# Mamba-style state-space mixer with convolution and gating, then a gated MLP

A Trainium2 kernel in raw Bass, and a series of changes to it. Each change is traced through the code, then its result is given.

The mixer phase runs 8 blocks of 128 tokens per batch row, each split into two 64-token steps, and the MLP phase follows. Within a block PE normalises nothing itself but transposes the inputs, projects ten events through the two `ps_proj` banks, and computes the chunked recurrence in `ps_x`, `ps_y` and `ps_tok`. ACT evacuates PSUM and evaluates Silu, Exp and the squares, DVE does the masks, the convolution taps after the first, state updates and residual sums, Pool does the differences and scales, and SP issues most of the DMAs. Each engine runs its own in-order queue, and only semaphore counts order one engine against another. Most buffers exist once, so a wait often protects both the data that is read and the bank or buffer that is overwritten.

## The inputs

The reference program's inputs, by name, type and shape:

~~~text
L0_attn_hidden_states: float32 [2, 1024, 512]
L0_attn_residual: float32 [2, 512, 512]
L0_attn_W_in: float32 [512, 2368]
L0_attn_conv_w: float32 [1280, 4]
L0_attn_conv_b: float32 [1280]
L0_attn_A_log: float32 [64]
L0_attn_D: float32 [64]
L0_attn_dt_bias: float32 [64]
L0_attn_norm_w: float32 [1024]
L0_attn_W_out: float32 [1024, 512]
L0_attn_mup_vector: float32 [2368]
L0_ffn_gate_w: float32 [1408, 512]
L0_ffn_up_w: float32 [1408, 512]
L0_ffn_down_w: float32 [512, 1408]
L0_ffn_gate_s: float32 [1408]
L0_ffn_up_s: float32 [1408]
L0_ffn_down_s: float32 [512]
~~~

## The kernel

This version passes the check below. Parts that the changes do not touch are left out, as marked.

~~~python
import concourse.bass as bass
from concourse import mybir
from contextlib import ExitStack
import numpy as np
F32 = mybir.dt.float32
F32R = mybir.dt.float32r
I32 = mybir.dt.int32
I16 = mybir.dt.int16
ACT = mybir.ActivationFunctionType
ALU = mybir.AluOpType
P = 128
BATCH, LEN, HID = 2, 1024, 512
D_SSM, STATE, HEADS, TAPS = 1024, 128, 64, 4
HEAD = D_SSM // HEADS
INTER = 1408
EPS = 1e-5
BLOCKS = LEN // P
TOK = BATCH * P
KT = HID // P
ZT = D_SSM // P
CT = ZT + 2
PT = ZT + CT + 1
COLS = PT * P
Q = 64
STEPS = P // Q
GROUPS = 4
GH = HEADS // GROUPS
RING = GROUPS
LOWEST = -104.0
EVENTS = 10
PIECES = EVENTS + ZT // 2
DT_AT = 2 * D_SSM + 2 * STATE
AHEAD = 1
LOGN = 12
FOLDS = (ZT // 2, ZT // 4, ZT // 8)
C_MUP, C_CW, C_CB, C_D, C_NW, C_DTB, C_ALOG = 0, PT, PT + 4 * CT, PT + 5 * CT, PT + 5 * CT + ZT, PT + 5 * CT + 2 * ZT, PT + 5 * CT + 2 * ZT + 1
C_N = C_ALOG + 1
MT = INTER // P
BT = 512
NB = BATCH * LEN // BT
TT = BT // P
LOW_PARTS = 12
# ... lines 43 to 47 left out
class Handover:
    def __init__(self, nc, ctx, x1_dram, gate_w, up_w, down_w):
        def sb(ctx, name, shape, dt=F32):
            return ctx.enter_context(nc.sbuf_tensor(name, shape, dt))
        def sem(name):
            return ctx.enter_context(nc.semaphore(name))
# ... lines 54 to 89 left out
def mixer_phase(nc, x, w_in, w_out, packed, cum_dram, whole_dram, x1_dram, mlp_packed, down_s, hand):
    with ExitStack() as ctx:
        def sb(name, shape, dt=F32):
            return ctx.enter_context(nc.sbuf_tensor(name, shape, dt))
        def sem(name):
            return ctx.enter_context(nc.semaphore(name))
# ... lines 96 to 126 left out
        def pb(name, banks=1):
            return ctx.enter_context(nc.psum_tensor(name, [P, 512 * banks], F32))
# ... lines 129 to 133 left out
        DT, CUM, RUN, TO_END = range(4)
# ... lines 135 to 183 left out
        LANDED_PAD, LANDED_Z, LANDED_RING, EARLY, LANDED_XRES = 3, 5, 5 + RING, EVENTS + 1, EVENTS + 2
# ... lines 185 to 191 left out
        CONV_ORDER = [ZT, ZT + 1] + list(range(ZT))
        N_TAPS = CT * (TAPS - 1)
# ... lines 194 to 199 left out
        def half(b):
            return slice(b * Q, (b + 1) * Q)
        def cx_step(m, j):
            return cx[:, m, BATCH * j:BATCH * (j + 1), :].rearrange("p b t -> p (b t)")
        block = ctx.enter_context(nc.Block())
        @block.sync
        def _(sp):
# ... lines 207 to 234 left out
            def load_cums(i, j, g, opening=False):
                if not opening:
                    sp.wait_ge(ring_free, GROUPS * (STEPS * i + j - 1) + g + 1)
                for b in range(BATCH):
                    src = cum_dram[bass.ds(i, 1), j, b * HEADS + g * GH:b * HEADS + (g + 1) * GH, :].rearrange("a h t -> a (h t)")
                    sp.dma_start(ring[half(b), g, :, :].rearrange(flat),
                                 src.to_broadcast([Q, GH * Q])).then_inc(ring_in[g], 16)
            def load_res(i, j, first):
                if first:
                    sp.wait_ge(lo_made, LANDED_XRES)
                else:
                    sp.wait_ge(x1_out[j], 32 * i)
# ... lines 247 to 256 left out
            def body(i, first, last):
                if not first:
                    store_x1(i - 1, 0)
                load_res(i, 0, first)
                for g in range(GROUPS):
                    load_cums(i, 1, g)
                if not first:
                    store_x1(i - 1, 1)
                load_res(i, 1, first)
                if i + 2 < BLOCKS:
                    load_x(i + 2)
                if not last:
                    store_cum(i + 1)
                    store_whole(i + 1)
                    sp.wait_ge(cum_out, 32 * i + 64)
                    for g in range(GROUPS):
                        load_cums(i + 1, 0, g)
                    load_whole(i + 1, False)
            load_x(1)
            store_cum(0)
            store_whole(0)
            sp.wait_ge(lo_made, LANDED_RING)
            sp.wait_ge(cum_out, 32)
            for g in range(GROUPS):
# ... lines 281 to 285 left out
            body(BLOCKS - 1, False, True)
            sp.wait_ge(projected, EVENTS * BLOCKS)
            sp.dma_start(hand.xin[:], hand.x1_by_block[0]).then_inc(hand.x_in, 16)
            for k in range(KT):
# ... lines 290 to 299 left out
        def _(pool):
# ... lines 301 to 331 left out
            pool.tensor_scalar(neg_a[:], neg_a[:], -1.0, None, ALU.mult).then_inc(a_negated, 1)
            pool.wait_ge(lo_made, LANDED_PAD)
            pool.memset(xpad[:], 0.0).then_inc(zeroed, 1)
            pool.memset(state[:], 0.0).then_inc(zeroed, 1)
            def diff(i, j, g):
                c = STEPS * i + j
                pool.wait_ge(ring_in[g], 32 * (c + 1))
                pool.wait_ge(tokd_kept, c + 1)
                own = tokd[:, j, CUM, g * GH:(g + 1) * GH].unsqueeze(2).to_broadcast([P, GH, Q])
                pool.tensor_tensor(ring[:, g, :, :], own, ring[:, g, :, :], ALU.subtract).then_inc(diffed, 1)
# ... lines 342 to 355 left out
            def rms_scale(c, j):
                pool.wait_ge(gvar_made, c + 1)
                pool.tensor_tensor(gvar[:, j:j + 1], gvar[:, j:j + 1], eps[:, 0:1], ALU.add).then_inc(gvar_eps, 1)
                pool.wait_ge(gvar_eps, c + 1)
                pool.tensor_tensor(rs[:, j:j + 1], gvar[:, j:j + 1], minus_half[:, 0:1], ALU.pow).then_inc(rs_made, 1)
            def body(i, first, last):
                for j in range(STEPS):
                    c = STEPS * i + j
                    opening, closing = first and j == 0, last and j == 1
                    if j == 0 and not last:
                        norm_scale(i + 1)
                        normalise(i + 1)
                    if not opening:
                        fold_squares(c - 1)
                    if not closing:
                        fade_state(i, j)
                    if not opening:
                        rms_scale(c - 1, 1 - j)
                    if not closing:
                        for g in range(GROUPS):
                            diff(i + j, 1 - j, g)
# ... lines 377 to 391 left out
        def _(act):
# ... lines 393 to 403 left out
            def norm_hi(j, b):
                act.wait_ge(xn_turned, 2 * j + b + 1)
                act.activation(xn_hi[:, :, b * P:(b + 1) * P], ps_proj[b][:].rearrange("p (k t) -> p k t", k=KT),
                               ACT.Copy).then_inc(xn_hi_made, 1)
            def evacuate(j, e):
                act.wait_ge(projected, EVENTS * j + e + 1)
                if e == 0:
                    act.wait_ge(dt_made, j)
                    for made, part, f in ((dt_abs, dt_e, ACT.Abs), (evacuated, dt_v, ACT.Relu)):
                        for b in range(BATCH):
                            r = slice(b * HEADS, (b + 1) * HEADS)
                            last = act.activation(part[r, :], ps_proj[0][r, b * P:(b + 1) * P], f,
                                                  bias=consts[r, C_DTB:C_DTB + 1], scale=consts[r, C_MUP + PT - 1:C_MUP + PT])
                        last.then_inc(made, 1)
                    act.wait_ge(dt_abs, j + 1)
                    act.activation(dt_e[:], dt_e[:], ACT.Exp, scale=-1.0).then_inc(dt_exp, 1)
                    act.wait_ge(dt_exp, j + 1)
                    act.wait_ge(cum_made, j)
                    act.activation(dt_p[:], dt_e[:], ACT.Copy, scale=log_c[-1]).then_inc(soft_step, 1)
                    return
                if e == 1:
                    act.wait_ge(halo_kept, j)
                if e == 6:
                    act.wait_ge(gate_made, STEPS * j)
                for h, m in enumerate(event_tiles(e)):
                    src = ps_proj[e % 2][:, h * TOK:(h + 1) * TOK].rearrange("p (b t) -> p b t", b=BATCH)
                    if m < ZT:
                        made = act.activation(sz[:, m, :, :], src, ACT.Silu, scale=col(C_MUP + m))
                    else:
                        steps = cin[:, m - ZT, :, TAPS - 1:].rearrange("p (j b) t -> p b j t", b=BATCH)
                        made = act.activation(steps, src.rearrange("p b (j t) -> p b j t", j=STEPS), ACT.Copy, scale=col(C_MUP + m))
                made.then_inc(evacuated, 1)
            def make_run(i):
# ... lines 437 to 439 left out
                act.wait_ge(tokd_turned, STEPS * i)
                act.activation(dts[:, RUN, :], dts[:, CUM, :], ACT.Exp).then_inc(run_made, 1)
                for j in range(STEPS):
                    at = (j + 1) * Q - 1
                    made = act.activation(dts[:, TO_END, half(j)], dts[:, CUM, half(j)], ACT.Exp, scale=-1.0,
                                          bias=dts[:, CUM, at:at + 1])
                made.then_inc(to_end_made, 1)
            def first_taps(j, tiles):
                lo, hi = min(tiles), max(tiles) + 1
                act.wait_ge(evacuated, EVENTS * j + (2 if lo >= ZT else 3 + lo // 2))
                act.activation(cin[:, lo:hi, BATCH:, 0:TAPS - 1], cin[:, lo:hi, 0:BATCH, Q:], ACT.Copy).then_inc(halo_in, 1)
                if lo >= ZT:
                    act.wait_ge(tok_turned, STEPS * j)
                    act.wait_ge(carry_made, STEPS * j)
                else:
                    act.wait_ge(x_turned, STEPS * j)
                    act.wait_ge(skip_made, STEPS * j)
                act.wait_ge(halo_in, (CT // 2) * j + CONV_ORDER.index(lo) // 2 + 1)
                for m in tiles:
                    act.activation(cx[:, m, :, :], cin[:, m, :, 0:Q], ACT.Identity, bias=col(C_CB + m),
                                   scale=col(C_CW + 4 * m)).then_inc(tap_first, 1)
            def conv_silu(j, tiles):
                for m in tiles:
                    act.wait_ge(tap_made, N_TAPS * j + tap_at(m, TAPS - 1) + 1)
                    act.activation(cx[:, m, :, :], cx[:, m, :, :], ACT.Silu).then_inc(conv_made, 1)
            def keep_halo(j):
                act.wait_ge(tap_made, N_TAPS * (j + 1))
                act.activation(cin[:, :, 0:BATCH, 0:TAPS - 1], cin[:, :, BATCH:, Q:], ACT.Copy).then_inc(halo_kept, 1)
# ... lines 468 to 470 left out
            def keep_tokd(i, j):
                c = STEPS * i + j
                act.wait_ge(tokd_turned, c + 1)
                act.activation(tokd[:, j, :, :].rearrange("p n h -> p (n h)"), ps_tokd, ACT.Copy).then_inc(tokd_kept, 1)
            def clamp(c, g):
                act.wait_ge(diffed, GROUPS * c + g + 1)
                act.activation(ring[:, g, :, :], ring[:, g, :, :], ACT.Relu).then_inc(clamped, 1)
            def fade(c, g):
                act.wait_ge(clamped, GROUPS * c + g + 1)
                act.activation(ring[:, g, :, :], ring[:, g, :, :], ACT.Exp, scale=-1.0).then_inc(faded, 1)
            def make_skip(i, j):
                act.wait_ge(conv_made, CT * (i + 1))
                act.wait_ge(y_made, STEPS * i + j)
                for m in range(ZT):
                    made = act.activation(skip[:, m, :], cx_step(m, j), ACT.Copy, scale=col(C_D + m))
                made.then_inc(skip_made, 1)
# ... lines 487 to 490 left out
            def square(c):
                act.wait_ge(g_split, c + 1)
                act.wait_ge(ss_made, c)
                act.activation(sq[:].rearrange("p m (b t) -> p m b t", b=BATCH), ps_y_by_tile, ACT.Square).then_inc(squared, 1)
            def mean_square(c, j):
                act.wait_ge(ss_made, c + 1)
                act.wait_ge(rs_made, c)
                act.activation(gvar[:, j:j + 1], ps_ss, ACT.Copy, scale=1.0 / D_SSM).then_inc(gvar_made, 1)
            def store_x1(i, j):
                act.wait_ge(x1_made, STEPS * i + j + 1)
                for b in range(BATCH):
                    act.dma_start(x1_by_step[STEPS * i + j, b, :, :], xres[half(b), j, :]).then_inc(x1_out[j], 16)
            def body(i, first, last):
# ... lines 504 to 515 left out
                if not first:
                    evacuate(i, 6)
                    evacuate(i, 7)
                else:
                    for n in range(EARLY, PIECES):
                        weight_hi(n)
                    act.wait_ge(lo_made, PIECES)
                make_skip(i, 0)
                evacuate(i, 8)
                keep_tokd(i, 1)
                evacuate(i, 9)
                if not last:
                    norm_hi(i + 1, 0)
                    norm_hi(i + 1, 1)
                if not first:
                    mean_square(c - 1, 1)
                gate_hi(c)
                if not last:
                    evacuate(i + 1, 0)
                c = STEPS * i + 1
                keep_tok(c)
                clamp(c, 0)
                square(c - 1)
                clamp(c, 1)
                fade(c, 0)
                if not last:
                    evacuate(i + 1, 1)
                clamp(c, 2)
                fade(c, 1)
                clamp(c, 3)
                fade(c, 2)
                fade(c, 3)
                if not last:
                    evacuate(i + 1, 2)
                    first_taps(i + 1, CONV_ORDER[0:2])
                make_skip(i, 1)
                if not last:
                    first_taps(i + 1, CONV_ORDER[2:4])
                    evacuate(i + 1, 3)
                    first_taps(i + 1, CONV_ORDER[4:6])
                    make_run(i + 1)
                    evacuate(i + 1, 4)
                    first_taps(i + 1, CONV_ORDER[6:8])
                    conv_silu(i + 1, CONV_ORDER[0:4])
                    evacuate(i + 1, 5)
                    first_taps(i + 1, CONV_ORDER[8:10])
                    conv_silu(i + 1, CONV_ORDER[4:8])
                mean_square(c - 1, 0)
                if not last:
                    conv_silu(i + 1, CONV_ORDER[8:10])
                    keep_halo(i + 1)
                    keep_tokd(i + 1, 0)
                gate_hi(c)
            weight_hi(0)
            weight_hi(1)
            norm_hi(0, 0)
            norm_hi(0, 1)
            for n in range(2, 6):
                weight_hi(n)
            act.wait_ge(zeroed, 7)
            evacuate(0, 0)
            evacuate(0, 1)
            first_taps(0, CONV_ORDER[0:2])
            weight_hi(6)
            evacuate(0, 2)
            first_taps(0, CONV_ORDER[2:4])
            weight_hi(7)
            make_run(0)
            evacuate(0, 3)
            first_taps(0, CONV_ORDER[4:6])
            weight_hi(8)
            evacuate(0, 4)
            first_taps(0, CONV_ORDER[6:8])
            conv_silu(0, CONV_ORDER[0:2])
            weight_hi(9)
            evacuate(0, 5)
            first_taps(0, CONV_ORDER[8:10])
            conv_silu(0, CONV_ORDER[2:4])
            weight_hi(10)
            act.wait_ge(lo_made, LANDED_Z)
            evacuate(0, 6)
            conv_silu(0, CONV_ORDER[4:6])
            evacuate(0, 7)
            conv_silu(0, CONV_ORDER[6:10])
            keep_halo(0)
            keep_tokd(0, 0)
            body(0, True, False)
            for i in range(1, BLOCKS - 1):
                body(i, False, False)
            body(BLOCKS - 1, False, True)
            c = STEPS * BLOCKS - 1
            store_x1(BLOCKS - 1, 0)
# ... lines 608 to 617 left out
        def _(dve):
            def weight_lo(n):
                dve.wait_ge(hi_made, n + 1)
                hi, lo, raw = piece(n)
                if n < EVENTS:
                    dve.tensor_tensor(lo, raw, hi, ALU.subtract).then_inc(lo_made, 1)
                    return
                for k in range(2):
                    made = dve.scalar_tensor_tensor(lo[:, k, :], raw[:, k, :], col(C_NW + 2 * (n - EVENTS) + k),
                                                    hi[:, k, :], ALU.mult, ALU.subtract)
                made.then_inc(lo_made, 1)
            def norm_stats(j):
                dve.wait_ge(x_in, 16 * j + 16)
                for b in range(BATCH):
                    dve.bn_stats(stats[:, b, :], xin[:, b, :]).then_inc(stats_made, 1)
                dve.wait_ge(stats_made, 2 * j + 2)
                dve.sem_inc(stats_seen, 1)
                for b in range(BATCH):
                    dve.bn_aggr(moments[:, b, :], stats[:, b, :]).then_inc(moments_made, 1)
# ... lines 637 to 644 left out
            def make_dt(j, opening=False):
                dve.wait_ge(soft_step, LOGN * (j + 1))
                if not opening:
                    dve.wait_ge(tokd_turned, STEPS * j)
                dve.tensor_tensor(dts[:, DT, :], dt_v[:], dt_p[:], ALU.add).then_inc(dt_made, 1)
            def make_d(j):
                dve.wait_ge(dt_made, j + 1)
                dve.tensor_scalar(dt_p[:], dts[:, DT, :], neg_a[:], LOWEST, ALU.mult, ALU.max).then_inc(d_made, 1)
            def make_cum(j, opening=False):
# ... lines 654 to 657 left out
            def weigh_to_end(j):
                dve.wait_ge(to_end_made, j + 1)
                dve.tensor_tensor(dts[:, TO_END, :], dts[:, TO_END, :], dts[:, DT, :], ALU.mult).then_inc(end_weighed, 1)
            def conv_tap(j, tiles, k):
                for m in tiles:
# ... lines 663 to 671 left out
            def mask_cb(c):
                dve.wait_ge(tok_kept, c + 1)
                if c == 0:
                    dve.wait_ge(filled, 4)
                dve.tensor_tensor(ps_cb, ps_cb, causal[:], ALU.mult).then_inc(cb_made, 1)
            by_pair = xpad[:].rearrange("p (q o) d -> p q (o d)", o=2)
            PAIR = HEADS // 2
# ... lines 679 to 689 left out
            def make_xpad(i, j):
                c = STEPS * i + j
                dve.wait_ge(x_turned, c + 1)
                dve.wait_ge(tokd_kept, c + 1)
                dve.wait_ge(ring_free, GROUPS * c)
                for odd in range(2):
                    dve.tensor_tensor(xpad_half(odd), by_head_half(ps_x[:], odd), pick(tokd[:, j, DT, :], odd),
                                      ALU.mult).then_inc(xpad_made, 1)
            def make_xw(i, j):
                c = STEPS * i + j
                dve.wait_ge(update_made, 2 * c)
                dve.tensor_tensor(xw[:].rearrange(by_head, d=HEAD), ps_x[:].rearrange(by_head, d=HEAD), spread_heads(j, TO_END),
                                  ALU.mult).then_inc(xw_made, 1)
            def scale_carry(i, j):
                c = STEPS * i + j
# ... lines 705 to 708 left out
            def mix(c, g):
                dve.wait_ge(faded, GROUPS * c + g + 1)
                dve.wait_ge(cb_made, c + 1)
                dve.tensor_tensor(ring[:, g, :, :], ring[:, g, :, :], ps_cb.unsqueeze(1).to_broadcast([P, GH, Q]),
                                  ALU.mult).then_inc(mixed, 1)
            def update_state(c, h):
                dve.wait_ge(update_made, 2 * c + h + 1)
                dve.wait_ge(state_faded, c + 1)
                s = state[:, :, h * 512:(h + 1) * 512]
                dve.tensor_tensor(s, s, ps_x[:].rearrange("p (b n) -> p b n", b=BATCH), ALU.add).then_inc(state_made, 1)
            def make_y(c):
                dve.wait_ge(ring_free, GROUPS * (c + 1))
                dve.wait_ge(skip_made, c + 1)
                dve.tensor_tensor(ps_y_by_tile, ps_y_by_tile, skip[:].rearrange("p m (b t) -> p m b t", b=BATCH),
                                  ALU.add).then_inc(y_made, 1)
            def gate(i, j):
                dve.wait_ge(y_made, STEPS * i + j + 1)
                dve.wait_ge(evacuated, EVENTS * i + EVENTS)
                dve.tensor_tensor(ps_y_by_tile, ps_y_by_tile, sz[:, :, :, half(j)], ALU.mult).then_inc(gate_made, 1)
            def gate_lo(c):
                dve.wait_ge(g_hi_made, c + 1)
                dve.tensor_tensor(g_lo[:].rearrange("p m (b t) -> p m b t", b=BATCH), ps_y_by_tile,
                                  g_hi[:].rearrange("p m (b t) -> p m b t", b=BATCH), ALU.subtract).then_inc(g_split, 1)
            def make_x1(c):
                i, j = divmod(c, STEPS)
                dve.wait_ge(out_made, c + 1)
                dve.wait_ge(rs_made, c + 1)
                dve.wait_ge(xres_in[j], 32 * i + 32)
                dve.scalar_tensor_tensor(xres[:, j, :], ps_out[:], rs[:, j:j + 1], xres[:, j, :],
                                         ALU.mult, ALU.add).then_inc(x1_made, 1)
            def body(i, first, last):
                c = STEPS * i
                if not first:
                    gate_lo(c - 1)
                    make_x1(c - 2)
                if not last:
                    norm_stats(i + 1)
                mask_cb(c)
                make_xpad(i, 0)
                make_xw(i, 0)
                mix(c, 0)
                scale_carry(i, 0)
                for g in range(1, GROUPS):
                    mix(c, g)
                if first:
                    for n in range(EARLY, PIECES):
                        weight_lo(n)
                update_state(c, 0)
                if not last:
                    norm_lo(i + 1, 0)
                    norm_lo(i + 1, 1)
                update_state(c, 1)
                make_y(c)
                gate(i, 0)
                c = STEPS * i + 1
                gate_lo(c - 1)
                if last:
                    make_x1(c - 2)
                    mask_cb(c)
                    make_xpad(i, 1)
                    make_xw(i, 1)
                    mix(c, 0)
                    scale_carry(i, 1)
                    for g in range(1, GROUPS):
                        mix(c, g)
                    mlp_stats()
# ... lines 775 to 779 left out
                if not first:
                    make_x1(c - 2)
                mask_cb(c)
                soft(i + 1, 1)
# ... lines 784 to 787 left out
                scale_carry(i, 1)
                for g in range(1, GROUPS):
                    mix(c, g)
                for n in range(3, LOGN):
                    soft(i + 1, n)
                make_dt(i + 1)
                make_d(i + 1)
                make_cum(i + 1)
                conv_taps(i + 1, CONV_ORDER[0:2])
                conv_taps(i + 1, CONV_ORDER[2:4])
                update_state(c, 0)
                conv_taps(i + 1, CONV_ORDER[4:6])
                weigh_to_end(i + 1)
                conv_taps(i + 1, CONV_ORDER[6:8])
                conv_taps(i + 1, CONV_ORDER[8:10])
                update_state(c, 1)
                make_y(c)
                gate(i, 1)
            def low_halves_max(at, raw):
                low = raw.bitcast(I16).rearrange("p (n half) -> p n half", half=2)[:, :, 0]
                dve.tensor_reduce(hand.low_max[:, at:at + 1], low, mybir.AxisListType.X, ALU.max,
                                  apply_absolute_value=True).then_inc(hand.low_max_made, 1)
            def gate_low_max():
                for k in range(KT):
                    dve.wait_ge(hand.gate_in, 16 * KT)
                    low_halves_max(k, hand.wg[:, k, :])
            def up_low_max():
                for k in range(KT):
                    dve.wait_ge(hand.up_in, 16 * KT)
                    low_halves_max(KT + k, hand.wu[:, k, :])
                dve.wait_ge(hand.low_max_made, 2 * KT)
# ... lines 819 to 833 left out
            def mlp_norm_lo(t):
                dve.wait_ge(hand.xhi_made, t + 1)
                dve.tensor_tensor(hand.xn_lo[:, :, t * P:(t + 1) * P], ps_proj[t % 2][:].rearrange("p (k t) -> p k t", k=KT),
                                  hand.xn_hi[:, :, t * P:(t + 1) * P], ALU.subtract).then_inc(hand.split, 1)
            norm_stats(0)
            weight_lo(0)
            dve.wait_ge(rstd_made, 1)
# ... lines 841 to 855 left out
            conv_taps(0, CONV_ORDER[0:2])
            weight_lo(6)
            weigh_to_end(0)
            conv_taps(0, CONV_ORDER[2:4])
            weight_lo(7)
            conv_taps(0, CONV_ORDER[4:6])
            weight_lo(8)
            conv_taps(0, CONV_ORDER[6:8])
            conv_taps(0, CONV_ORDER[8:10])
            weight_lo(9)
            weight_lo(10)
            dve.wait_ge(zeroed, 9)
            body(0, True, False)
            for i in range(1, BLOCKS - 1):
                body(i, False, False)
            body(BLOCKS - 1, False, True)
            gate_lo(STEPS * BLOCKS - 1)
            make_x1(STEPS * BLOCKS - 2)
            for t in range(TT):
                mlp_norm_lo(t)
            up_low_max()
            make_x1(STEPS * BLOCKS - 1)
            dve.wait_ge(hand.low_in, 16)
            dve.tensor_reduce(hand.low_any[:, 0:1], hand.low_row[:, 0, :], mybir.AxisListType.X, ALU.max,
                              apply_absolute_value=True).then_inc(hand.low_any_made, 1)
        @block.tensor
        def _(pe):
            def turn_xn(j, b, opening=False):
                pe.wait_ge(xn_made, 2 * j + b + 1)
                if not opening:
                    pe.wait_ge(evacuated, EVENTS * j - 1 + b)
                for k in range(KT):
                    made = pe.transpose(ps_proj[b][:, k * P:(k + 1) * P], xin[:, b, k * P:(k + 1) * P], eye[:])
                made.then_inc(xn_turned, 1)
            def project(j, e, halves=(0, 1)):
                tiles = event_tiles(e)
                for h in halves[:len(tiles)]:
                    if h == 0 and e < 2:
                        pe.wait_ge(xn_split, 2 * j + 2)
                    elif h == 0:
                        pe.wait_ge(evacuated, EVENTS * j + e - 1)
                    m = tiles[h]
                    out = ps_proj[e % 2][:, h * TOK:(h + 1) * TOK]
                    cols = slice(m * P, (m + 1) * P)
                    for k in range(KT):
                        pe.matmul(out, win_hi[:, k, cols], xn_hi[:, k, :], start=(k == 0), stop=False)
                        pe.matmul(out, win_hi[:, k, cols], xn_lo[:, k, :], start=False, stop=False)
                        made = pe.matmul(out, win_lo[:, k, cols], xn_hi[:, k, :], start=False, stop=(k == KT - 1))
                    if m == tiles[-1]:
                        made.then_inc(projected, 1)
            def turn_tokd(i, j):
                c = STEPS * i + j
                pe.wait_ge(end_weighed, i + 1)
                pe.wait_ge(tokd_kept, c)
                if j == 1:
                    pe.wait_ge(mixed, GROUPS * c)
                elif c >= 2:
                    pe.wait_ge(gvar_made, c - 1)
                for n in range(4):
                    for b in range(BATCH):
                        made = pe.matmul(ps_tokd[half(b), n * HEADS:(n + 1) * HEADS], dts[half(b), n, half(j)], eye[half(b), half(b)],
                                         start=True, stop=True)
                made.then_inc(tokd_turned, 1)
            def turn_tok(i, j):
                c = STEPS * i + j
                pe.wait_ge(conv_made, CT * i + 2)
                pe.wait_ge(tokd_kept, c + 1)
                if c >= 2:
                    pe.wait_ge(gvar_made, c - 1)
                pe.transpose(ps_tok[:, 0:P], cx_step(ZT, j), eye[:])
                for b in range(BATCH):
                    made = pe.matmul(ps_tok[half(b), P:P + Q], cx[:, ZT, BATCH * j + b, :], cx[:, ZT + 1, BATCH * j + b, :], start=True, stop=True)
                made.then_inc(tok_turned, 1)
            def turn_x(i, j):
                c = STEPS * i + j
                pe.wait_ge(conv_made, CT * (i + 1))
                pe.wait_ge(state_made, STEPS * c)
                for m in range(ZT):
                    made = pe.transpose(ps_x[:, m * P:(m + 1) * P], cx_step(m, j), eye[:])
                made.then_inc(x_turned, 1)
            def carry(i, j):
                c = STEPS * i + j
                pe.wait_ge(xpad_made, 2 * c + 2)
                pe.wait_ge(xw_made, c + 1)
                for h in range(2):
                    for b in range(BATCH):
                        made = pe.matmul(ps_x[half(b), h * 512:(h + 1) * 512], cx[:, ZT + 1, BATCH * j + b, :],
                                         state[:, b, h * 512:(h + 1) * 512], start=True, stop=True)
                made.then_inc(carry_made, 1)
            def add_carry(c):
                pe.wait_ge(carry_scaled, c + 1)
                pe.wait_ge(squared, c)
                for m in range(ZT):
                    for b in range(BATCH):
                        made = pe.matmul(ps_y[:, b * 512 + m * Q:b * 512 + (m + 1) * Q], rows[half(b), m * P:(m + 1) * P], eye[half(b), half(b)],
                                         start=(m == 0), stop=False, is_transpose=True, skip_group_check=True)
                made.then_inc(carry_added, 1)
            def group(c, g):
                pe.wait_ge(mixed, GROUPS * c + g + 1)
                for q in range(2):
                    for n in range(GH // 8):
                        for pair in range(4):
                            h = 8 * n + 2 * pair + q
                            for b in range(BATCH):
                                at = b * 512 + (2 * g + n) * Q
                                made = pe.matmul(ps_y[32 * pair:32 * pair + 32, at:at + Q], xpad[half(b), g * GH + h, :],
                                                 ring[half(b), g, h, :], start=False, stop=(q == 1), skip_group_check=True)
                made.then_inc(ring_free, 1)
            def update(c, h):
                if h == 0:
                    pe.wait_ge(carry_scaled, c + 1)
                else:
                    pe.wait_ge(state_made, STEPS * c + 1)
                for b in range(BATCH):
                    made = pe.matmul(ps_x[:, b * 512:(b + 1) * 512], tok[half(b), :], xw[half(b), h * 512:(h + 1) * 512],
                                     start=True, stop=True)
                made.then_inc(update_made, 1)
            def project_out(c, tiles=range(ZT)):
                if tiles[0] == 0:
                    pe.wait_ge(g_split, c + 1)
                    pe.wait_ge(x1_made, c)
                    if isinstance(c, int) and c == 0:
                        pe.wait_ge(lo_made, PIECES)
                for k in tiles:
                    pe.matmul(ps_out[:], g_hi[:, k, :], wout_hi[:, k, :], start=(k == 0), stop=False)
                    pe.matmul(ps_out[:], g_hi[:, k, :], wout_lo[:, k, :], start=False, stop=False)
                    made = pe.matmul(ps_out[:], g_lo[:, k, :], wout_hi[:, k, :], start=False, stop=(k == ZT - 1))
                if tiles[-1] == ZT - 1:
                    made.then_inc(out_made, 1)
            def sum_squares(c):
                pe.wait_ge(sq_folded, len(FOLDS) * (c + 1))
                pe.wait_ge(mixed, min(GROUPS * (c + 2), GROUPS * STEPS * BLOCKS))
                if c % STEPS == 1 and c < STEPS * BLOCKS - 1:
                    pe.wait_ge(tokd_kept, c + 3)
                pe.matmul(ps_ss, sq[:, 0, :], ones[:], start=True, stop=True).then_inc(ss_made, 1)
            FIRST_HALF, SECOND_HALF = range(0, ZT // 2), range(ZT // 2, ZT)
            def body(i, first, last):
                c = STEPS * i
                turn_tok(i, 0)
                if not first:
                    project(i, 6)
                turn_x(i, 0)
                if not first:
                    project(i, 7)
                carry(i, 0)
                if not first:
                    project_out(c - 1, FIRST_HALF)
                add_carry(c)
                group(c, 0)
                if first:
                    pe.wait_ge(lo_made, EVENTS)
                project(i, 8)
                group(c, 1)
                update(c, 0)
                turn_tokd(i, 1)
                project(i, 9)
                group(c, 2)
                if not last:
                    turn_xn(i + 1, 0)
                    turn_xn(i + 1, 1)
                if not first:
                    sum_squares(c - 1)
                update(c, 1)
                group(c, 3)
                if not first:
                    project_out(c - 1, SECOND_HALF)
                if not last:
                    project(i + 1, 0)
                c = STEPS * i + 1
                turn_tok(i, 1)
                if not last:
                    project(i + 1, 1)
                turn_x(i, 1)
                if not last:
                    project(i + 1, 2)
                carry(i, 1)
                if not last:
                    project(i + 1, 3)
                add_carry(c)
                group(c, 0)
                if not last:
                    project(i + 1, 4)
                group(c, 1)
                if not last:
                    update(c, 0)
                    project(i + 1, 5)
                group(c, 2)
                project_out(c - 1, FIRST_HALF)
                sum_squares(c - 1)
                if not last:
                    update(c, 1)
                group(c, 3)
                if not last:
                    turn_tokd(i + 1, 0)
                project_out(c - 1, SECOND_HALF)
            pe.wait_ge(filled, 1)
            turn_xn(0, 0, True)
            turn_xn(0, 1, True)
            for e in range(8):
                pe.wait_ge(lo_made, e + 1)
                project(0, e)
            turn_tokd(0, 0)
            pe.wait_ge(zeroed, 9)
            body(0, True, False)
            for i in range(1, BLOCKS - 1):
                body(i, False, False)
            body(BLOCKS - 1, False, True)
            c = STEPS * BLOCKS - 1
            def mlp_turn(t):
                pe.wait_ge(hand.xn_made, t + 1)
                if t >= 2:
                    pe.wait_ge(hand.split, t - 1)
                else:
                    pe.wait_ge(evacuated, EVENTS * BLOCKS)
                for k in range(KT):
                    made = pe.transpose(ps_proj[t % 2][:, k * P:(k + 1) * P], hand.xin[:, t, k * P:(k + 1) * P], eye[:])
# ... lines 1072 to 1079 left out
def mlp_phase(nc, out, hand):
    with ExitStack() as ctx:
        def sb(name, shape, dt=F32):
            return ctx.enter_context(nc.sbuf_tensor(name, shape, dt))
        def sem(name):
            return ctx.enter_context(nc.semaphore(name))
# ... lines 1086 to 1094 left out
        pb = [ctx.enter_context(nc.psum_tensor(f"pb{n}", [P, BT], F32)) for n in range(8)]
# ... lines 1096 to 1110 left out
        FIRST_TILES = 3
        block = ctx.enter_context(nc.Block())
        @block.sync
        def _(sp):
# ... lines 1115 to 1118 left out
            for j in range(STEPS):
                sp.wait_ge(x1_out[j], 32 * BLOCKS)
            sp.wait_ge(turned, TT)
            load_x(1)
            def body(j, first, last):
                for t in range(TT):
                    if t == 1 and not (first or last):
                        sp.wait_ge(turned, TT * j + TT)
                        load_x(j + 1)
                    sp.wait_ge(stored[t % 2], AHEAD + 16 * (2 * j + t // 2))
                    sp.dma_start(res[:, t % 2, :], x_by_block[bass.ds(j, 1), :, t, :].rearrange("a p h -> (a p) h")).then_inc(res_in[t % 2], 16)
                    if t >= 1:
                        store(j, t - 1)
                store(j, TT - 1)
# ... lines 1133 to 1155 left out
            def body(j, first, last):
                if not (first or last):
                    norm_scale(j + 1)
                for t in range(TT):
                    pool.wait_ge(down_scaled, AHEAD + TT * j + t + 1)
                    pool.wait_ge(res_in[t % 2], 16 * (2 * j + t // 2 + 1))
                    pool.tensor_tensor(res[:, t % 2, :], res[:, t % 2, :], hidden[:, t % 2, :], ALU.add).then_inc(out_ready, 1)
# ... lines 1163 to 1181 left out
            def body(j, first, last):
                for m in range(MT):
                    n = MT * j + m
                    act.wait_ge(gu_made, n + 1)
                    if m >= 2:
                        act.wait_ge(hidden_made, AHEAD + n - 1)
                    else:
                        act.wait_ge(hidden_made, AHEAD + MT * j)
                    act.activation(silu_g[:, m % 2, :], ps_g[m % 2][:], ACT.Silu, scale=scales[:, m:m + 1]).then_inc(silu_made, 1)
                    if first and m + FIRST_TILES < MT:
                        weights_hi(m + FIRST_TILES)
                    act.wait_ge(hidden_made, AHEAD + n + 1)
                    act.activation(h_hi[:, m, :], hidden[:, m % 2, :], ACT.Copy).then_inc(hhi_made, 1)
                if not last:
                    for t in range(TT):
                        norm_hi(j + 1, t)
# ... lines 1198 to 1237 left out
            def body(j, first, last):
                for m in range(MT):
                    n = MT * j + m
                    if first and m == MT - 1:
                        dve.wait_ge(low_row_in, 16)
                        dve.tensor_reduce(hand.low_any[:, 1:2], hand.low_row[:, 1, :], mybir.AxisListType.X, ALU.max,
                                          apply_absolute_value=True).then_inc(hand.low_any_made, 1)
                    dve.wait_ge(silu_made, n + 1)
                    if m >= 2:
                        dve.wait_ge(h_split, n - 1)
                    else:
                        dve.wait_ge(out_ready, AHEAD + TT * j)
                    dve.scalar_tensor_tensor(hidden[:, m % 2, :], ps_u[m % 2][:], scales[:, MT + m:MT + m + 1],
                                             silu_g[:, m % 2, :], ALU.mult, ALU.mult).then_inc(hidden_made, 1)
                    if first and m < len(hand.down_parts):
                        down_low_max(m)
                    if first and m == len(hand.down_parts):
                        all_low_max()
                    dve.wait_ge(hhi_made, n + 1)
                    dve.tensor_tensor(h_lo[:, m, :], hidden[:, m % 2, :], h_hi[:, m, :], ALU.subtract).then_inc(h_split, 1)
                    if m == 2 and not last:
                        norm(j + 1)
                    if m == 5 and not last:
                        normalise(j + 1)
                dve.wait_ge(h_split, MT * j + MT)
                scale_down(j, 0)
                scale_down(j, 1)
                if not last:
                    for t in range(TT):
                        norm_lo(j + 1, t)
                scale_down(j, 2)
                scale_down(j, 3)
# ... lines 1270 to 1342 left out
def kernel(**inputs):
# ... lines 1344 to 1346 left out
    A, M = "L0_attn_", "L0_ffn_"
# ... lines 1348 to 1365 left out
    d = {name: nc.dram_tensor(name, v.shape, mybir.dt.from_np(v.dtype), kind="ExternalInput").ap() for name, v in arrays.items()}
    out = nc.dram_tensor("out", (BATCH, LEN, HID), F32, kind="ExternalOutput").ap()
    cum_dram = nc.dram_tensor("cum_dram", (BLOCKS, STEPS, BATCH * HEADS, Q), F32, kind="Internal").ap()
    whole_dram = nc.dram_tensor("whole_dram", (BLOCKS, BATCH * HEADS, STEPS), F32, kind="Internal").ap()
    x1_dram = nc.dram_tensor("x1_dram", (BATCH, LEN, HID), F32, kind="Internal").ap()
# ... lines 1371 to 1377 left out
~~~

## The check

Each version is built for the chip and then run in the instruction-level simulator with its race detector on. The run must end, and the outputs must be finite and agree with the reference within bounds. A version can fail by a data race (a PSUM bank conflict among them), a semaphore race, a deadlock, NaN or inf, wrong values, a read of memory that it has not written, or a refusal by the build. The simulator fills memory that was never written with NaN and refuses most reads of bytes that still belong to an earlier tile.

## Change 1, to the kernel above

~~~diff
--- before.py
+++ after.py
@@ -905,7 +905,9 @@
                         made.then_inc(projected, 1)
             def turn_tokd(i, j):
                 c = STEPS * i + j
-                pe.wait_ge(end_weighed, i + 1)
+                pe.wait_ge(to_end_made, i + 1)
+                pe.wait_ge(dt_made, i + 1)
+                pe.wait_ge(run_made, i + 1)
                 pe.wait_ge(tokd_kept, c)
                 if j == 1:
                     pe.wait_ge(mixed, GROUPS * c)
@@ -936,7 +938,6 @@
             def carry(i, j):
                 c = STEPS * i + j
                 pe.wait_ge(xpad_made, 2 * c + 2)
-                pe.wait_ge(xw_made, c + 1)
                 for h in range(2):
                     for b in range(BATCH):
                         made = pe.matmul(ps_x[half(b), h * 512:(h + 1) * 512], cx[:, ZT + 1, BATCH * j + b, :],
@@ -964,6 +965,7 @@
             def update(c, h):
                 if h == 0:
                     pe.wait_ge(carry_scaled, c + 1)
+                    pe.wait_ge(xw_made, c + 1)
                 else:
                     pe.wait_ge(state_made, STEPS * c + 1)
                 for b in range(BATCH):
~~~

The change lets turn_tokd wait on to_end_made, dt_made and run_made in place of end_weighed, and moves the wait on xw_made from carry to the first half of update. Two things are to be checked: whether turn_tokd reads dts[:, TO_END, :] only after weigh_to_end has multiplied it, and whether carry overwrites ps_x only after make_xw has read it.

`weigh_to_end` multiplies `dts[:, TO_END, :]` on DVE, and `turn_tokd` reads that row on PE. `to_end_made` counts only ACT's exponentials, so it does not cover the product, but older waits do. Before `turn_tokd(0, 0)` PE has waited for `lo_made` 8, and `weight_lo(7)` stands behind `weigh_to_end(0)` on DVE. `turn_tokd(i + 1, 0)` waits for `gvar_made` 2i + 1. On ACT `mean_square(2i, 0)` follows `conv_silu(i + 1, CONV_ORDER[4:8])`, whose last taps DVE issues behind `weigh_to_end(i + 1)`. This place holds.

`make_xw` reads all of `ps_x`, and `carry` writes `ps_x` with `start=True`. DVE issues the two instructions of `make_xpad`, then `make_xw`. `carry(0, 0)` now waits only for `xpad_made` 2, which the second `make_xpad` instruction supplies. `xw_made` is awaited in `update(c, 0)`, queued behind `carry`.

Nothing orders PE's write after the read by `make_xw(0, 0)`. By the Trainium skill's page "PSUM — Partial Sum Buffer" two engines on one bank and quadrant collide, and here the matmul also replaces the values still to be read.

Verdict: it fails with a data race.

Result: the version failed with a data race.

~~~text
PsumBankConflict: PSUM bank conflict (core 0): PE WRITE(ps_x) and the earlier DVE READ(ps_x) both use PSUM bank 4, partitions 0-31, and nothing orders them: the earlier instruction is DVE instruction #73 and engine PE is only synchronized with DVE instructions through #72. Two engines may not access one 2048-byte PSUM bank within the same 32-partition quadrant at the same time, reads included and whether or not their bytes overlap (here partitions 0-127 on DVE and 0-63 on PE): the bank is one single-ported RAM per partition and the hardware does not arbitrate. On trn2 the NEFF runs to completion and NRT reports TRAINIUM_NC_ERROR_TYPE_PSUM_COLLISION (NRT_EXEC_COMPLETED_WITH_ERR, code 1004), a colliding read can return corrupted data and a colliding Activation or DVE write is mostly dropped; measured for every pairing of a PE write, an Activation read or write and a DVE read or write in one block, clean across quadrants and across banks. Order the two with a semaphore wait, or put them on different banks. (neuron-cc's scheduler fences such pairs, in a pass concourse does not run; Tile serializes the accesses to each PSUM bank.)
[cut]
~~~

## Change 2, to the kernel above

~~~diff
--- before.py
+++ after.py
@@ -992,19 +992,15 @@
             def body(i, first, last):
                 c = STEPS * i
                 turn_tok(i, 0)
-                if not first:
-                    project(i, 6)
                 turn_x(i, 0)
-                if not first:
-                    project(i, 7)
+                if first:
+                    pe.wait_ge(lo_made, EVENTS)
+                project(i, 8)
                 carry(i, 0)
                 if not first:
                     project_out(c - 1, FIRST_HALF)
                 add_carry(c)
                 group(c, 0)
-                if first:
-                    pe.wait_ge(lo_made, EVENTS)
-                project(i, 8)
                 group(c, 1)
                 update(c, 0)
                 turn_tokd(i, 1)
@@ -1017,10 +1013,10 @@
                     sum_squares(c - 1)
                 update(c, 1)
                 group(c, 3)
+                if not last:
+                    project(i + 1, 0)
                 if not first:
                     project_out(c - 1, SECOND_HALF)
-                if not last:
-                    project(i + 1, 0)
                 c = STEPS * i + 1
                 turn_tok(i, 1)
                 if not last:
@@ -1048,6 +1044,9 @@
                 if not last:
                     turn_tokd(i + 1, 0)
                 project_out(c - 1, SECOND_HALF)
+                if not last:
+                    project(i + 1, 6)
+                    project(i + 1, 7)
             pe.wait_ge(filled, 1)
             turn_xn(0, 0, True)
             turn_xn(0, 1, True)
~~~

The change issues events 6 and 7 of project at the end of the previous body, event 8 before carry(i, 0), and event 0 before the second half of project_out. Two things are to be checked: whether evacuate(i, 6), awaited by project(i, 8), can finish without carry(i, 0), and whether each moved project overwrites its ps_proj bank only after that bank's last reader.

`evacuate(i, 6)` waits for `projected` 10i + 7 and `gate_made` 2i. For i >= 1, `project(i, 6)` is now issued at the end of PE's previous body. `gate(i - 1, 1)` follows `make_y(2i - 1)`, whose `ring_free` 8i comes from `group(2i - 1, 3)`, also in that previous body. Both stand ahead of `project(i, 8)` and of `carry(i, 0)`, so the evacuation does not need the carry. For i = 0, `evacuate(0, 6)` is in ACT's prologue, and `lo_made` 10 comes from `weight_lo(9)`, which DVE issues before its first body.

Event e writes `ps_proj[e % 2]`, and from e = 2 on `project` waits for `evacuated` EVENTS * j + e - 1. Event 6 waits for 10j + 5, which is event 4's evacuation; event 7 for 10j + 6, event 5's; event 8 for 10j + 7, event 6's. Each is the same bank's last reader.

`project(i + 1, 0)` keeps its wait for `xn_split` 2i + 4, and the `project_out` it passes writes `ps_out`. PE still issues events 0 to 9 in order, so every `projected` count keeps its meaning.

Verdict: it passes the check.

Result: the version passed the check.

## Change 3, to the kernel above

~~~diff
--- before.py
+++ after.py
@@ -542,26 +542,27 @@
                     evacuate(i + 1, 1)
                 clamp(c, 2)
                 fade(c, 1)
+                if not last:
+                    evacuate(i + 1, 2)
                 clamp(c, 3)
                 fade(c, 2)
                 fade(c, 3)
                 if not last:
-                    evacuate(i + 1, 2)
+                    evacuate(i + 1, 3)
                     first_taps(i + 1, CONV_ORDER[0:2])
                 make_skip(i, 1)
                 if not last:
                     first_taps(i + 1, CONV_ORDER[2:4])
-                    evacuate(i + 1, 3)
                     first_taps(i + 1, CONV_ORDER[4:6])
                     make_run(i + 1)
                     evacuate(i + 1, 4)
                     first_taps(i + 1, CONV_ORDER[6:8])
                     conv_silu(i + 1, CONV_ORDER[0:4])
                     evacuate(i + 1, 5)
+                mean_square(c - 1, 0)
+                if not last:
                     first_taps(i + 1, CONV_ORDER[8:10])
                     conv_silu(i + 1, CONV_ORDER[4:8])
-                mean_square(c - 1, 0)
-                if not last:
                     conv_silu(i + 1, CONV_ORDER[8:10])
                     keep_halo(i + 1)
                     keep_tokd(i + 1, 0)
@@ -740,14 +741,13 @@
                 c = STEPS * i
                 if not first:
                     gate_lo(c - 1)
-                    make_x1(c - 2)
-                if not last:
-                    norm_stats(i + 1)
                 mask_cb(c)
                 make_xpad(i, 0)
                 make_xw(i, 0)
                 mix(c, 0)
                 scale_carry(i, 0)
+                if not first:
+                    make_x1(c - 2)
                 for g in range(1, GROUPS):
                     mix(c, g)
                 if first:
@@ -803,6 +803,8 @@
                 update_state(c, 1)
                 make_y(c)
                 gate(i, 1)
+                if i + 2 < BLOCKS:
+                    norm_stats(i + 2)
             def low_halves_max(at, raw):
                 low = raw.bitcast(I16).rearrange("p (n half) -> p n half", half=2)[:, :, 0]
                 dve.tensor_reduce(hand.low_max[:, at:at + 1], low, mybir.AxisListType.X, ALU.max,
@@ -865,6 +867,7 @@
             weight_lo(9)
             weight_lo(10)
             dve.wait_ge(zeroed, 9)
+            norm_stats(1)
             body(0, True, False)
             for i in range(1, BLOCKS - 1):
                 body(i, False, False)
~~~

The change moves evacuate events 2 and 3 and mean_square earlier, puts make_x1(c - 2) behind scale_carry, and runs norm_stats one block further ahead. Two things are to be checked: whether scale_carry can finish before project_out gets the x1_made that make_x1 now gives later, and whether norm_stats(i + 2) overwrites stats and moments only after their last readers for block i + 1.

With c = 2i, `project_out(c - 1, FIRST_HALF)` waits for `x1_made` c - 1, which `make_x1(c - 2)` gives, now behind `scale_carry(i, 0)`. On PE `carry(i, 0)`, whose product is scaled there, stands ahead of that `project_out`. Its waits, `xpad_made` 2c + 2 and `xw_made` c + 1, are met by DVE calls ahead of `scale_carry`. `make_x1(c - 2)` then needs `out_made` c - 1 from `project_out(c - 2, SECOND_HALF)`, in PE's previous body, and `rs_made` c - 1, which rests on `mean_square(c - 2, 0)` in ACT's previous body. No step waits for the `project_out` that is held back.

`stats` and `moments` carry no block index. `bn_aggr` reads `stats` and gives `moments_made`, for which Pool's `norm_scale(i + 1)` waits. The moments of block i + 1 serve Pool's `norm_scale(i + 1)` and `normalise(i + 1)`. `turn_xn(i + 1, 1)` waits for `xn_made` 2i + 4, and `group(2i + 1, 3)` follows it on PE. `make_y(2i + 1)` waits for that group's `ring_free` 8i + 8, and `norm_stats(i + 2)` stands behind `make_y`. Both buffers are free when it writes.

Verdict: it passes the check.

Result: the version passed the check.

## Change 4, on top of change 3

~~~diff
--- before.py
+++ after.py
@@ -559,10 +559,10 @@
                     first_taps(i + 1, CONV_ORDER[6:8])
                     conv_silu(i + 1, CONV_ORDER[0:4])
                     evacuate(i + 1, 5)
-                mean_square(c - 1, 0)
-                if not last:
                     first_taps(i + 1, CONV_ORDER[8:10])
                     conv_silu(i + 1, CONV_ORDER[4:8])
+                mean_square(c - 1, 0)
+                if not last:
                     conv_silu(i + 1, CONV_ORDER[8:10])
                     keep_halo(i + 1)
                     keep_tokd(i + 1, 0)
@@ -910,10 +910,6 @@
                 c = STEPS * i + j
                 pe.wait_ge(end_weighed, i + 1)
                 pe.wait_ge(tokd_kept, c)
-                if j == 1:
-                    pe.wait_ge(mixed, GROUPS * c)
-                elif c >= 2:
-                    pe.wait_ge(gvar_made, c - 1)
                 for n in range(4):
                     for b in range(BATCH):
                         made = pe.matmul(ps_tokd[half(b), n * HEADS:(n + 1) * HEADS], dts[half(b), n, half(j)], eye[half(b), half(b)],
@@ -923,8 +919,6 @@
                 c = STEPS * i + j
                 pe.wait_ge(conv_made, CT * i + 2)
                 pe.wait_ge(tokd_kept, c + 1)
-                if c >= 2:
-                    pe.wait_ge(gvar_made, c - 1)
                 pe.transpose(ps_tok[:, 0:P], cx_step(ZT, j), eye[:])
                 for b in range(BATCH):
                     made = pe.matmul(ps_tok[half(b), P:P + Q], cx[:, ZT, BATCH * j + b, :], cx[:, ZT + 1, BATCH * j + b, :], start=True, stop=True)
@@ -987,9 +981,7 @@
                     made.then_inc(out_made, 1)
             def sum_squares(c):
                 pe.wait_ge(sq_folded, len(FOLDS) * (c + 1))
-                pe.wait_ge(mixed, min(GROUPS * (c + 2), GROUPS * STEPS * BLOCKS))
-                if c % STEPS == 1 and c < STEPS * BLOCKS - 1:
-                    pe.wait_ge(tokd_kept, c + 3)
+                pe.wait_ge(gvar_made, c)
                 pe.matmul(ps_ss, sq[:, 0, :], ones[:], start=True, stop=True).then_inc(ss_made, 1)
             FIRST_HALF, SECOND_HALF = range(0, ZT // 2), range(ZT // 2, ZT)
             def body(i, first, last):
~~~

The change delays mean_square(c - 1, 0), drops the mixed and gvar_made waits from turn_tokd and turn_tok, and gives sum_squares one wait on gvar_made for its mixed and tokd_kept waits. Two things are to be checked: whether turn_tokd's writes to ps_tokd share no bank with mix's concurrent reads of ps_cb, and whether sum_squares's write is ordered against every other access to ps_ss's bank.

`mask_cb` masks in `ps_cb` the product that `turn_tok` writes to `ps_tok[half(b), P:P + Q]`. `ps_proj`, `ps_x`, `ps_y` and `ps_out` fill seven 512-column banks, so `ps_tokd` and `ps_ss` lie in the eighth with `ps_tok`. DVE issues `mix(0, 0)`, `scale_carry(0, 0)`, then `mix(0, 1)` to `mix(0, 3)`. On PE `turn_tokd(0, 1)` follows `group(0, 1)`, which waits for `mixed` 2, and `update(0, 0)`, which waits for `carry_scaled` 1. Its own waits are `end_weighed` 1 and `tokd_kept` 1. The version it starts from also waits for `mixed` 4. Without that, PE's write to `ps_tokd` is unordered against `mix(0, 2)` and `mix(0, 3)` reading `ps_cb`. The Trainium skill's PSUM page calls this a collision, since bank and quadrants are the same.

`sum_squares(c)` now waits for `gvar_made` c, which puts it behind `mean_square(c - 1, ...)` but no longer behind `mix(c + 1, 3)`. `sum_squares(0)` follows `group(1, 2)`, hence `mixed` 7, while `mix(1, 3)` is the eighth and still reads the bank unawaited. That second fault lies in the second step of PE's body, so `turn_tokd(0, 1)` collides first.

Verdict: it fails with a data race.

Result: the version failed with a data race.

~~~text
PsumBankConflict: PSUM bank conflict (core 0): PE WRITE(ps_tok) and the earlier DVE READ(ps_tok) both use PSUM bank 2, partitions 0-31, and nothing orders them: the earlier instruction is DVE instruction #78 and engine PE is only synchronized with DVE instructions through #76. Two engines may not access one 2048-byte PSUM bank within the same 32-partition quadrant at the same time, reads included and whether or not their bytes overlap (here partitions 0-127 on DVE and 0-63 on PE): the bank is one single-ported RAM per partition and the hardware does not arbitrate. On trn2 the NEFF runs to completion and NRT reports TRAINIUM_NC_ERROR_TYPE_PSUM_COLLISION (NRT_EXEC_COMPLETED_WITH_ERR, code 1004), a colliding read can return corrupted data and a colliding Activation or DVE write is mostly dropped; measured for every pairing of a PE write, an Activation read or write and a DVE read or write in one block, clean across quadrants and across banks. Order the two with a semaphore wait, or put them on different banks. (neuron-cc's scheduler fences such pairs, in a pass concourse does not run; Tile serializes the accesses to each PSUM bank.)
[cut]
~~~
